# A change to a kernel

A Trainium2 kernel in raw Bass. Each change is traced through the code before it is run; then its result is given, and at the end why.

## The inputs

The reference program's inputs, by name, type and shape:

~~~text
x: float32 [12500, 128]
src: int32 [212500]
dst: int32 [212500]
edge_weight: float32 [212500]
L0_gnn_W1: float32 [128, 64]
L0_gnn_a_src1: float32 [64]
L0_gnn_a_dst1: float32 [64]
L0_gnn_b1: float32 [64]
L0_gnn_W2: float32 [64, 128]
L0_gnn_a_src2: float32 [128]
L0_gnn_a_dst2: float32 [128]
L0_gnn_b2: float32 [128]
L1_gnn_Wq: float32 [128, 128]
L1_gnn_bq: float32 [128]
L1_gnn_Wk: float32 [128, 128]
L1_gnn_bk: float32 [128]
L1_gnn_Wv: float32 [128, 128]
L1_gnn_bv: float32 [128]
L1_gnn_Wskip: float32 [128, 128]
L1_gnn_bskip: float32 [128]
L1_gnn_Wo: float32 [128, 128]
L1_gnn_bo: float32 [128]
L1_gnn_g1: float32 [128]
L1_gnn_b1: float32 [128]
L1_gnn_Wf1: float32 [128, 512]
L1_gnn_bf1: float32 [512]
L1_gnn_Wf2: float32 [512, 128]
L1_gnn_bf2: float32 [128]
L1_gnn_g2: float32 [128]
L1_gnn_b2: float32 [128]
L2_gnn_Wm: float32 [257, 128]
L2_gnn_bm: float32 [128]
L2_gnn_W1: float32 [256, 128]
L2_gnn_b1: float32 [128]
L2_gnn_W2: float32 [128, 128]
L2_gnn_b2: float32 [128]
~~~

## The kernel

This version passes the check below. Parts that the changes do not touch are left out, as marked.

~~~python
import concourse.bass as bass
from concourse import mybir
from contextlib import ExitStack
P = 128
G = 16
GE = G * P
SLOTS = 3
RING = 6
QUAD = 4
QUADS = G // QUAD
NT = 125
BANK = 512
BIG = 1e30
C_IN = 128
HID = 64
# ... lines 16 to 38 left out
    where, at = {}, 0
# ... lines 40 to 43 left out
def build(nc, t, out):
    fp32, i32 = mybir.dt.float32, mybir.dt.int32
    ALU, ACT, AX = mybir.AluOpType, mybir.ActivationFunctionType, mybir.AxisListType
    DVE_ONLY, SP_ONLY = (mybir.EngineType.DVE,), (mybir.EngineType.SP,)
    ds = bass.ds
    N = t["x"].shape[0]
    E = t["src"].shape[0]
    NCH, NG = chunk_counts(E)
# ... lines 52 to 54 left out
    _, CONST = constants()
# ... lines 56 to 74 left out
    whole = Phase()
    def dram(name, shape, dt=fp32):
        return nc.dram_tensor(name, shape, dt, kind="Internal").ap()
    def sbuf(ctx, name, shape, dt=fp32):
        return ctx.enter_context(nc.sbuf_tensor(f"{name}_{ctx.number}", list(shape), dt))
    def psum(ctx, name, shape):
        return ctx.enter_context(nc.psum_tensor(f"{name}_{ctx.number}", list(shape), fp32))
    def sem(ctx, name):
        ctx.semaphores.append(nc.alloc_semaphore(f"{name}_{ctx.number}"))
        return ctx.semaphores[-1]
    def wait(eng, semaphore, value):
        if not isinstance(value, int) or value > 0:
            eng.wait_ge(semaphore, value)
# ... lines 88 to 94 left out
    def over_partitions(ap, n):
        return bass.AP(ap.tensor, ap.offset, [[0, n], *[list(d) for d in ap.ap]])
# ... lines 97 to 107 left out
        def __init__(self, eng, semaphore, past=None):
# ... lines 109 to 129 left out
    win_base = dram("win_base", (NCH,), i32)
# ... lines 131 to 136 left out
    x3 = dram("x3", (N, C_IN))
    h1_T = dram("h1_T", (C_IN, N))
    q_rows = dram("q_rows", (NW, C_IN))
    kv_rows = dram("kv_rows", (N, 2 * C_IN))
    h2_T = dram("h2_T", (C_IN, N))
# ... lines 142 to 145 left out
    src_idx = sbuf(whole, "src_idx", [P, NCH], i32)
    def const(name, rows=P, cols=None):
# ... lines 148 to 153 stand in the diff
    def halves_of(S):
# ... lines 155 to 193 left out
    def gat_weights(ctx, w, a_src, a_dst, k_in, k_out):
        return dict(
            w=sbuf(ctx, "w", [k_in, k_out]), w_T=sbuf(ctx, "w_T", [k_out, k_in]),
# ... lines 197 to 212 stand in the diff
        TURNS = N // TURN
        TILES = NCH // P
        SMALL = TILES % WIDE or WIDE
        GROUPS = [range(0, SMALL)] + [range(a, a + WIDE) for a in range(SMALL, TILES, WIDE)]
        UNITS = [(group, part) for group in range(len(GROUPS)) for part in range(3)]
# ... lines 218 to 221 left out
        with Phase() as ctx:
# ... lines 223 to 250 left out
                sem(ctx, n) for n in ("w_turned", "w_T_copied", "wa_ready", "weights_ready"))
# ... lines 252 to 258 left out
                sem(ctx, n) for n in ("steps", "group_ready", "unit_turned", "unit_ready", "edges_stored", "rest_stored"))
# ... lines 260 to 264 left out
            with nc.Block() as block:
# ... lines 266 to 271 left out
                    def load_x(i):
                        move_rows(sp, x[i % 3], turn_rows(t["x"], i), x_in[i % 3])
# ... lines 274 to 276 left out
                        def load(to, ap):
                            loads_of[n] += 16
                            sp.dma_start(to, ap).then_inc(edges_in[n], 16)
# ... lines 280 to 436 left out
                def _(pe):
# ... lines 438 to 455 left out
                    def turn_unit(u):
                        n, part = UNITS[u]
# ... lines 458 to 468 left out
                            turn_unit(unit_of_turn[i])
# ... lines 470 to 480 stand in the diff
            parts = buffers("parts", 2, NT, WIDE, 2, HID)
            scores = buffers("scores", 2, NT, WIDE, 2)
            w_T_ps = psum(ctx, "w_T_ps", [C_IN, HID])
# ... lines 484 to 491 stand in the diff
                                      "src_ready", "dst_turned", "dst_copied"))
            cols = lambda n: slice(n * TURN, (n + 1) * TURN)
            there = lambda n: 0 <= n < TURNS
# ... lines 495 to 504 stand in the diff
                        move_rows(sp, turn_rows(table1, n), rows[n % 3], stored[n % 3])
                    for m in range(3):
                        sp.wait_ge(stored[m], ROWS_MOVED * len(range(m, TURNS, 3)))
                @block.vector
                def _(dve):
                    for m in range(3):
                        last = nc.vector.memset(rows[m][:, :, HID + 1:ROW1], 1.0)
# ... lines 512 to 520 stand in the diff
                        dve.wait_ge(den_ready, n + 1)
                        nc.vector.reciprocal(rden[n % 2][:], rden[n % 2][:]).then_inc(rden_ready, 1)
                        dve.wait_ge(rden_ready, n + 1)
                        wait(dve, stored[n % 3], ROWS_MOVED * (n // 3))
# ... lines 525 to 528 left out
                    def times(n):
                        dve.wait_ge(h_ready, n + 1)
                        h = rows[n % 3][:, :, 0:HID]
                        nc.vector.tensor_tensor(parts[n % 2][:], spread(h, [ROW1, WIDE], [0, 2], [1, HID]),
                                                spread(to_scores[:], [0, WIDE], [HID, 2], [1, HID]), ALU.mult).then_inc(parts_ready, 1)
                    def score(n):
                        wait(dve, src_ready, n - 1)
# ... lines 536 to 545 stand in the diff
                @block.scalar
                def _(act):
# ... lines 548 to 557 left out
                    for k in range(TURNS + 2):
# ... lines 559 to 562 left out
                        if there(k - 2):
# ... lines 564 to 570 stand in the diff
                        for s in range(WIDE):
# ... lines 572 to 584 left out
                    last.then_inc(to_scores_made, 1)
                    for k in range(TURNS + 1):
                        if there(k + 1):
# ... lines 588 to 595 stand in the diff
        for d in range(HD):
            load(to[d * HEADS:(d + 1) * HEADS, :], bass.AP(ap.tensor, ap.offset + d * n, [[HD * n, HEADS], [1, n]]))
    class Rows:
        def __init__(self, ctx, name, eps):
            buffers = lambda n, *shape: [sbuf(ctx, f"{name}_{n}{m}", list(shape)) for m in range(2)]
# ... lines 601 to 624 left out
        def act_scale(self, act, n, to, rows, kind=ACT.Identity):
            act.wait_ge(self.shift_ready, n + 1)
            for s in range(WIDE):
                last = nc.scalar.activation(to[:, s, :], rows[:, s, :], kind,
                                            bias=self.shift[n % 2][:, s:s + 1], scale=self.rstd[n % 2][:, s:s + 1])
            return last
    def nodes_third():
        TURNS = N // TURN
# ... lines 633 to 639 stand in the diff
            b_v_raw = sbuf(ctx, "b_v_raw", [NT, C_IN])
# ... lines 641 to 647 stand in the diff
# ... lines 648 to 652 left out
# ... lines 653 to 661 stand in the diff
# ... lines 662 to 665 left out
            with nc.Block() as block:
                @block.sync
# ... lines 668 to 677 stand in the diff
                    load(w_v_raw[:], t["L1_gnn_Wv"])
# ... lines 679 to 704 left out
                def _(pool):
                    over_tiles = lambda row: spread(row, [0, WIDE], [1, C_IN])
                    def shift_x(n):
                        pool.wait_ge(x_in[n % 3], ROWS_MOVED * (n // 3 + 1))
                        nc.gpsimd.tensor_tensor(x[n % 3][:], x[n % 3][:], over_tiles(bias[:]), ALU.add).then_inc(x_shifted, 1)
# ... lines 710 to 716 stand in the diff
# ... lines 717 to 721 left out
                def _(dve):
# ... lines 723 to 728 stand in the diff
# ... lines 729 to 762 left out
                def _(act):
# ... lines 764 to 772 left out
                    for k in range(-1, TURNS + 1):
# ... lines 774 to 779 left out
                        if there(k + 1):
                            wait(act, turned, k)
                            norm.act_scale(act, k + 1, y[(k + 1) % 2], xn[(k + 1) % 3], ACT.Relu).then_inc(y_ready, 1)
# ... lines 783 to 789 stand in the diff
                            last = nc.tensor.matmul(conv[s], of_tile(acc[0:ROW1, 0, cols(n)], s), w_gat[:], start=True, stop=True)
# ... lines 791 to 852 left out
        def load(self, sp, g, slot):
            H, mine = self.heads, self.structure_in[slot]
            wait(sp, self.shifted, g - SLOTS + 1)
            sp.wait_ge(self.begun, 1)
            rows = chunk_starts(g) if H == 1 else seg_start[ds(g * G, G), :, :].rearrange("c h e -> (c h) e")
            sp.dma_start(self.start[slot][:], rows).then_inc(mine, 16)
            sp.dma_start(self.end[slot][:, 0:P - 1], rows[:, 1:P]).then_inc(mine, 16)
            sp.dma_start(self.one[slot][:], over_partitions(one_seg[ds(g * G, G)], H)).then_inc(mine, 16)
# ... lines 861 to 949 left out
    def load_bases(base, c, n, engines):
        _, values = nc.values_load_multi_w_load_instructions(
            base[0:1, ds(c, n)], engines=engines, min_val=0, max_val=N,
            skip_runtime_bounds_check_because="a dst, or N for padding")
        return values
    def edges_gat(first):
        with Phase() as ctx:
# ... lines 957 to 961 left out
            base = sbuf(ctx, "base", [1, NCH], i32)
# ... lines 963 to 969 left out
            copied = sem(ctx, "copied")
            window = psum(ctx, "window", [P, QUADS, QUAD, P])
            fixed_in = sem(ctx, "fixed_in")
            first, steps = sem(ctx, "first"), sem(ctx, "steps")
            distance, hot_ready, summed, added = (sem(ctx, n) for n in ("distance", "hot_ready", "summed", "added"))
            AFTER = {1: "score", 3: "last", 5: "running", 7: "shift", 11: "scales", 14: "weights"}
            with nc.Block() as block:
                @block.sync
                def _(sp):
                    sp.dma_start(local[:], dst_local).then_inc(fixed_in, 16)
                    sp.dma_start(copies[:], last_local).then_inc(fixed_in, 16)
# ... lines 981 to 985 left out
                    def body(g, slot):
                        sm.load(sp, g, slot)
                        if first:
                            ap = chunk_starts(g)
# ... lines 990 to 995 stand in the diff
# ... lines 996 to 998 left out
                def _(dve):
# ... lines 1000 to 1009 left out
                    def pick(c, k, slot, at):
                        return nc.vector.scalar_tensor_tensor(
                            picked[:, k % 2, :], iota, local[:, ds(c, 1)], acc[:, 1, ds(at, P)],
                            ALU.is_equal, ALU.mult, accum_out=dst_score[slot][:, k:k + 1])
                    done = [0]
                    def pick_first(c0, slot):
                        for q in range(0, G, 4):
                            at = load_bases(base, c0 + q, 4, DVE_ONLY)
                            for k in range(q, q + 4):
                                done[0] += 1
                                pick(c0 + k, k, slot, at[k - q]).then_inc(first, 1)
                                dve.wait_ge(first, done[0])
                    def add(g, slot, k, at):
                        if k % QUAD == 0:
                            dve.wait_ge(summed, g * QUADS + (k // QUAD + 1))
                        wait(dve, added, g * G + k)
                        win = acc[0:ROW1, 0, ds(at, P)]
                        nc.vector.scalar_tensor_tensor(win, win, sm.rescale[slot][0:ROW1, k:k + 1], window[0:ROW1, k // QUAD, k % QUAD, :],
                                                       ALU.mult, ALU.add).then_inc(added, 1)
# ... lines 1029 to 1120 left out
    def edges_transformer():
        PAIR = 2
        PAIRS = G // PAIR
        with Phase() as ctx:
# ... lines 1125 to 1130 left out
            BASES = 6
# ... lines 1132 to 1141 left out
                sem(ctx, n) for n in ("steps", "distance", "hot_ready", "hot_T_turned", "hot_T_ready",
                                      "q_expanded", "multiplied"))
# ... lines 1144 to 1148 left out
            with nc.Block() as block:
                @block.sync
                def _(sp):
                    def load_base(g):
                        wait(sp, added, (g - BASES + 1) * G)
                        sp.dma_start(base[:, g % BASES * G:(g % BASES + 1) * G], win_base[g * G:(g + 1) * G].rearrange("(a c) -> a c", a=1)
                                     ).then_inc(base_in[g % BASES], 16)
# ... lines 1156 to 1176 left out
                        load_q(g, 0)
# ... lines 1178 to 1183 stand in the diff
                @block.vector
# ... lines 1185 to 1368 left out
    def nodes_fourth():
        TURNS = N // TURN
# ... lines 1371 to 1387 stand in the diff
            n1, xs, y, zs = (buffers(n, 2, NT, WIDE, C_IN) for n in ("n1", "xs", "y", "zs"))
            norm1, norm2, norm3 = (Rows(ctx, n, eps) for n in ("norm1", "norm2", "norm3"))
            bank = [psum(ctx, f"bank{n}", [P, BANK]) for n in range(8)]
            by_tile = lambda b: b[0:NT, 0:WIDE * C_IN].rearrange("p (s c) -> p s c", s=WIDE)
# ... lines 1392 to 1401 stand in the diff
             zs_ready, zs_copied) = (sem(ctx, n) for n in (
# ... lines 1403 to 1408 left out
            with nc.Block() as block:
# ... lines 1410 to 1425 stand in the diff
                    load(b_ff1[:], t["L1_gnn_bf1"].rearrange("(j k) -> k j", k=P))
# ... lines 1427 to 1475 left out
                def _(dve):
# ... lines 1477 to 1481 left out
                    def normalise(n):
                        dve.wait_ge(inverted, n + 1)
                        wait(dve, projected, n - 1)
# ... lines 1485 to 1491 stand in the diff
                    normalise(0)
                    dve.wait_ge(folded, 2)
# ... lines 1494 to 1529 left out
                def _(act):
# ... lines 1531 to 1554 left out
                    for k in range(STEPS):
# ... lines 1556 to 1575 left out
                        if there(k - 3):
# ... lines 1577 to 1583 stand in the diff
                    nc.tensor.matmul(bank[0][:, 2 * C_IN:3 * C_IN], w_skip_T[:], w_out_raw[:], start=True, stop=False)
                    nc.tensor.matmul(bank[0][:, 2 * C_IN:3 * C_IN], ident, ident, start=False, stop=True)
                    nc.tensor.matmul(bank[0][:, 3 * C_IN:3 * C_IN + 1], w_out_raw[:], b_skip[:], start=True, stop=True).then_inc(folded, 1)
# ... lines 1587 to 1659 left out
    def edges_max():
        with Phase() as ctx:
# ... lines 1662 to 1664 left out
# ... lines 1665 to 1671 stand in the diff
            COLUMNS = 3
# ... lines 1673 to 1675 left out
            fixed_in = sem(ctx, "fixed_in")
            local_in, start_in = ([sem(ctx, f"{n}{m}") for m in range(SLOTS)] for n in ("local_in", "start_in"))
            messages, scanned, turned_ready, max_ready, hot_ready, summed, added = (
                sem(ctx, n) for n in ("messages", "scanned", "turned_ready", "max_ready", "hot_ready", "summed", "added"))
            BACK = 5
            def steps(eng, step):
# ... lines 1682 to 1684 left out
# ... lines 1685 to 1691 stand in the diff
                        wait(sp, scanned, (g - SLOTS + 1) * QUADS)
# ... lines 1693 to 1699 stand in the diff
                @block.vector
                def _(dve):
# ... lines 1702 to 1708 stand in the diff
# ... lines 1709 to 1716 left out
                        if three_back:
# ... lines 1718 to 1721 left out
# ... lines 1722 to 1728 stand in the diff
                                win = acc[:, 0, ds(at[k], P)]
                                nc.vector.tensor_tensor(win, win, window[:, (g * QUADS + j) % COLUMNS, k, :], ALU.add).then_inc(added, 1)
                    steps(dve, step)
                @block.scalar
                def _(act):
# ... lines 1734 to 1739 left out
                    steps(act, step)
# ... lines 1741 to 1747 stand in the diff
# ... lines 1748 to 1772 left out
                    steps(pe, step)
# ... lines 1774 to 1793 stand in the diff
# ... lines 1794 to 1796 left out
            with nc.Block() as block:
                @block.sync
                def _(sp):
                    def load_z(n):
                        sp.dma_start(z_T[n % 3][:], h2_T[:, cols(n)]).then_inc(z_in[n % 3], 16)
# ... lines 1802 to 1816 stand in the diff
                    load_x(2)
# ... lines 1818 to 1829 left out
                    for m in range(3):
                        sp.wait_ge(x_stored[m], ROWS_MOVED * len(range(m, TURNS, 3)))
                    for m in range(2):
# ... lines 1833 to 1846 stand in the diff
                        nc.vector.scalar_tensor_tensor(agg[n % 2][:], dst_ps[n % 2][:, 0:TURN], b_m[:], acc[:, 0, cols(n)], ALU.add, ALU.add
# ... lines 1848 to 1866 left out
# ... lines 1867 to 1873 stand in the diff
                        nc.scalar.activation(hidden[n % 2][:], hidden_ps[n % 2][:, 0:TURN], ACT.Relu, bias=b_1[:]).then_inc(hidden_ready, 1)
                    def scale(n):
                        wait(act, h_stored[n % 2], ROWS_MOVED * (n // 2))
                        norm.act_scale(act, n, h[n % 2], xn[n % 3], ACT.Relu).then_inc(h_ready, 1)
                    for k in range(TURNS + 3):
# ... lines 1879 to 1882 left out
                        if there(k):
# ... lines 1884 to 1890 stand in the diff
                        nc.tensor.matmul(dst_ps[n % 2][:, 0:TURN], w_dst[:], z_T[n % 3][:], start=True, stop=True).then_inc(dst_ready, 1)
# ... lines 1892 to 1902 left out
                    for k in range(-1, TURNS + 1):
# ... lines 1904 to 1910 stand in the diff
                            update(k - 1)
    def edges_mean():
        with Phase() as ctx:
# ... lines 1914 to 1916 left out
            base = sbuf(ctx, "base", [1, NCH], i32)
# ... lines 1918 to 1920 left out
            fixed_in = sem(ctx, "fixed_in")
            local_in = [sem(ctx, f"local_in{m}") for m in range(SLOTS)]
            hot_ready, summed, added = (sem(ctx, n) for n in ("hot_ready", "summed", "added"))
            with nc.Block() as block:
                @block.sync
# ... lines 1926 to 1931 stand in the diff
# ... lines 1932 to 1980 left out
    def nodes_last():
# ... lines 1982 to 1992 stand in the diff
                @block.sync
# ... lines 1994 to 2000 stand in the diff
                        move_rows(sp, turn_rows(out, n), xn[n % 4], stored[n % 4])
# ... lines 2002 to 2061 left out
~~~

## The check

Each version is built for the chip and then run in the instruction-level simulator with its race detector on. The run must end, and the outputs must be finite and agree with the reference within bounds. A version can fail by a data race, a semaphore race, a deadlock, NaN or inf, wrong values, a read of memory that it has not written, or a refusal by the build. The simulator fills memory that was never written with NaN and refuses most reads of bytes that still belong to an earlier tile. The race detector takes semaphore waits and drains, with what follows from them, as order. Queue order serves between TensorE's matmuls and transposes, except in the row-tile case below; on another engine it does not order a compute instruction's write after an earlier compute instruction's read, whatever the distance. It also counts as data races, when nothing orders them, two engines on one PSUM bank and 32-partition quadrant, reads included; two matmuls from different row tiles of one tiling mode into one bank and quadrant; and two Pool instructions in which different Q7 cores both read or both write the same 16 partitions, the cores being counted from each operand's start partition. A wait on an engine's compute instruction covers its earlier compute instructions. Most reads of SBUF or PSUM bytes last written under another tensor's name are refused, padding included.

## Change 1, to the kernel above

~~~diff
--- before.py
+++ after.py
@@ -148,6 +148,50 @@
         at, n = CONST[name]
         return consts[0:rows, at:at + (cols or n)]
     ident, iota, ones = const("ident"), const("iota"), const("ones")
+    WIDE = 4
+    TURN = WIDE * NT
+    assert N % TURN == 0
+    def turn_rows(table, i):
+        return table[i * TURN:(i + 1) * TURN, :].rearrange("(p s) c -> p s c", s=WIDE)
+    SHARED = NT // 16 * 16
+    ROWS_MOVED = 2 * 16
+    def move_rows(eng, to, from_, semaphore):
+        eng.dma_start(to[0:SHARED], from_[0:SHARED]).then_inc(semaphore, 16)
+        eng.dma_start(to[SHARED:NT], from_[SHARED:NT]).then_inc(semaphore, 16)
+    def by_feature(ap):
+        return ap.rearrange("(f a) -> f a", a=1)
+    ahead_w = sbuf(whole, "ahead_w", [P, 3 * C_IN + 4])
+    ahead_x = sbuf(whole, "ahead_x", [P, WIDE * C_IN])
+    ahead_rows = ahead_x[0:NT, :].rearrange("p (s c) -> p s c", s=WIDE)
+    ahead_columns = ahead_x[:, 0:TURN]
+    ahead_in = {n: sem(whole, f"ahead_in_{n}") for n in ("second", "third", "fourth", "fifth")}
+    first_in = {n: sem(whole, f"first_in_{n}") for n in ("third", "fourth", "fifth", "last")}
+    def load_ahead(sp, stage):
+        load = lambda to, ap: sp.dma_start(to, ap).then_inc(ahead_in[stage], 16)
+        if stage == "second":
+            load(ahead_w[0:HID, 0:C_IN], t["L0_gnn_W2"])
+            load(ahead_w[:, C_IN:C_IN + 1], by_feature(t["L0_gnn_a_src2"]))
+            load(ahead_w[:, C_IN + 1:C_IN + 2], by_feature(t["L0_gnn_a_dst2"]))
+            load(ahead_w[0:NT, 2 * C_IN:2 * C_IN + HID], over_partitions(t["L0_gnn_b1"], NT))
+        elif stage == "third":
+            load(ahead_w[0:HID, 0:C_IN], t["L0_gnn_W2"])
+            load(ahead_w[0:NT, C_IN:2 * C_IN], over_partitions(t["L0_gnn_b2"], NT))
+            move_rows(sp, ahead_rows, turn_rows(t["x"], 0), first_in[stage])
+        elif stage == "fourth":
+            load(ahead_w[:, 0:C_IN], t["L1_gnn_Wo"])
+            load(ahead_w[:, C_IN:2 * C_IN], t["L1_gnn_Wskip"])
+            load(ahead_w[:, 3 * C_IN:3 * C_IN + 1], by_feature(t["L1_gnn_bskip"]))
+            load(ahead_w[:, 3 * C_IN + 1:3 * C_IN + 2], by_feature(t["L1_gnn_bo"]))
+            sp.dma_start(ahead_columns, h1_T[:, 0:TURN]).then_inc(first_in[stage], 16)
+        elif stage == "fifth":
+            load(ahead_w[:, 0:C_IN], t["L2_gnn_Wm"][0:C_IN, :])
+            load(ahead_w[:, C_IN:2 * C_IN], t["L2_gnn_W1"][0:C_IN, :])
+            load(ahead_w[0:NT, 2 * C_IN:3 * C_IN], over_partitions(t["L2_gnn_b2"], NT))
+            load(ahead_w[:, 3 * C_IN:3 * C_IN + 1], by_feature(t["L2_gnn_bm"]))
+            load(ahead_w[:, 3 * C_IN + 1:3 * C_IN + 2], by_feature(t["L2_gnn_b1"]))
+            sp.dma_start(ahead_columns, h2_T[:, 0:TURN]).then_inc(first_in[stage], 16)
+        else:
+            move_rows(sp, ahead_rows, turn_rows(x3, 0), first_in[stage])
     def turns_of(S):
         assert N % (NT * S) == 0
         return N // (NT * S)
@@ -197,16 +241,6 @@
             a=sbuf(ctx, "a", [k_out, 2]), w_T_ps=psum(ctx, "w_T_ps", [k_out, k_in]),
             wa_ps=psum(ctx, "wa_ps", [k_in, 2]), to_dst=sbuf(ctx, "to_dst", [k_in, P]),
             to_src=sbuf(ctx, "to_src", [k_in, k_out + 1]), loads=((w, a_src, a_dst)))
-    WIDE = 4
-    TURN = WIDE * NT
-    assert N % TURN == 0
-    def turn_rows(table, i):
-        return table[i * TURN:(i + 1) * TURN, :].rearrange("(p s) c -> p s c", s=WIDE)
-    SHARED = NT // 16 * 16
-    ROWS_MOVED = 2 * 16
-    def move_rows(eng, to, from_, semaphore):
-        eng.dma_start(to[0:SHARED], from_[0:SHARED]).then_inc(semaphore, 16)
-        eng.dma_start(to[SHARED:NT], from_[SHARED:NT]).then_inc(semaphore, 16)
     def of_tile(columns, s):
         return columns[:, s:TURN:WIDE]
     def prepare_and_first():
@@ -470,11 +504,9 @@
     def nodes_second():
         TURNS = N // TURN
         with Phase() as ctx:
-            w = sbuf(ctx, "w", [HID, C_IN])
+            w, a, bias = ahead_w[0:HID, 0:C_IN], ahead_w[:, C_IN:C_IN + 2], ahead_w[0:NT, 2 * C_IN:2 * C_IN + HID]
             w_T = sbuf(ctx, "w_T", [C_IN, HID])
-            a = sbuf(ctx, "a", [C_IN, 2])
             to_scores = sbuf(ctx, "to_scores", [NT, 2, HID])
-            bias = sbuf(ctx, "bias", [NT, HID])
             buffers = lambda name, n, *shape: [sbuf(ctx, f"{name}{m}", list(shape)) for m in range(n)]
             rden = buffers("rden", 2, NT, WIDE)
             rows = buffers("rows", 3, NT, WIDE, ROW1)
@@ -484,8 +516,8 @@
             to_scores_ps = psum(ctx, "to_scores_ps", [NT, 2, HID])
             sums_ps, dst_ps = ([psum(ctx, f"{n}{m}", [P, BANK]) for m in range(2)] for n in ("sums_ps", "dst_ps"))
             sums_of = lambda n: sums_ps[n % 2][0:NT, 0:WIDE * ROW1].rearrange("p (s c) -> p s c", s=WIDE)
-            weights_in, bias_in, w_turned, w_T_copied, to_scores_made, weights_ready, ones_set = (
-                sem(ctx, n) for n in ("weights_in", "bias_in", "w_turned", "w_T_copied", "to_scores_made", "weights_ready", "ones_set"))
+            w_turned, w_T_copied, to_scores_made, weights_ready, ones_set = (
+                sem(ctx, n) for n in ("w_turned", "w_T_copied", "to_scores_made", "weights_ready", "ones_set"))
             stored = [sem(ctx, f"stored{m}") for m in range(3)]
             turned, den_ready, rden_ready, divided, h_ready, parts_ready, scores_ready, src_ready, dst_turned, dst_copied = (
                 sem(ctx, n) for n in ("turned", "den_ready", "rden_ready", "divided", "h_ready", "parts_ready", "scores_ready",
@@ -495,10 +527,6 @@
             with nc.Block() as block:
                 @block.sync
                 def _(sp):
-                    sp.dma_start(w[:], t["L0_gnn_W2"]).then_inc(weights_in, 16)
-                    sp.dma_start(a[:, 0:1], t["L0_gnn_a_src2"].rearrange("(k a) -> k a", a=1)).then_inc(weights_in, 16)
-                    sp.dma_start(a[:, 1:2], t["L0_gnn_a_dst2"].rearrange("(k a) -> k a", a=1)).then_inc(weights_in, 16)
-                    sp.dma_start(bias[:], over_partitions(t["L0_gnn_b1"], NT)).then_inc(bias_in, 16)
                     sp.wait_ge(ones_set, 1)
                     for n in range(TURNS):
                         sp.wait_ge(src_ready, n + 1)
@@ -512,9 +540,7 @@
                     last.then_inc(ones_set, 1)
                     dve.wait_ge(w_turned, 1)
                     nc.vector.tensor_copy(w_T[:], w_T_ps[:]).then_inc(w_T_copied, 1)
-                    dve.wait_ge(to_scores_made, 1)
-                    nc.vector.tensor_copy(to_scores[:], to_scores_ps[:]).then_inc(weights_ready, 1)
-                    dve.wait_ge(bias_in, 16)
+                    dve.wait_ge(ahead_in["second"], 64)
                     def divide(n):
                         dve.wait_ge(turned, n + 1)
                         nc.vector.tensor_scalar(rden[n % 2][:], sums_of(n)[:, :, HID + 1], EPS_SM, None, ALU.add).then_inc(den_ready, 1)
@@ -536,10 +562,13 @@
                         wait(dve, dst_turned, n - 1)
                         dve.wait_ge(parts_ready, n + 1)
                         nc.vector.tensor_reduce(scores[n % 2][:], parts[n % 2][:], axis=AX.X, op=ALU.add).then_inc(scores_ready, 1)
-                    dve.wait_ge(weights_ready, 1)
                     for k in range(TURNS + 1):
                         if there(k):
                             divide(k)
+                        if k == 0:
+                            dve.wait_ge(to_scores_made, 1)
+                            nc.vector.tensor_copy(to_scores[:], to_scores_ps[:]).then_inc(weights_ready, 1)
+                            dve.wait_ge(weights_ready, 1)
                         if there(k - 1):
                             times(k - 1)
                             score(k - 1)
@@ -564,7 +593,7 @@
                             put_dst(k - 2)
                 @block.tensor
                 def _(pe):
-                    pe.wait_ge(weights_in, 48)
+                    pe.wait_ge(ahead_in["second"], 64)
                     nc.tensor.transpose(w_T_ps[:], w[:], ident[0:HID, 0:HID]).then_inc(w_turned, 1)
                     def turn_sums(n):
                         wait(pe, divided, n - 1)
@@ -588,8 +617,6 @@
                             turn_sums(k + 1)
                         if there(k - 1):
                             turn_dst(k - 1)
-    def by_feature(ap):
-        return ap.rearrange("(f a) -> f a", a=1)
     def head_major_to_dim_major(ap):
         return spread(ap, [1, HD], [HD, HEADS])
     def load_by_dim(load, to, ap, n):
@@ -633,7 +660,7 @@
         QKV = 3 * C_IN
         with Phase() as ctx:
             w_gat = sbuf(ctx, "w_gat", [ROW1, C_IN + 1])
-            bias = sbuf(ctx, "bias", [NT, C_IN])
+            w_raw, bias = ahead_w[0:HID, 0:C_IN], ahead_w[0:NT, C_IN:2 * C_IN]
             w_qkv = sbuf(ctx, "w_qkv", [C_IN, QKV])
             b_qkv = sbuf(ctx, "b_qkv", [NT, QKV])
             w_v_raw = sbuf(ctx, "w_v_raw", [C_IN, C_IN])
@@ -641,7 +668,8 @@
             eps = sbuf(ctx, "eps", [NT, 1])
             buffers = lambda name, n, *shape: [sbuf(ctx, f"{name}{m}", list(shape)) for m in range(n)]
             rden = buffers("rden", 2, NT, WIDE)
-            x, xn = (buffers(n, 3, NT, WIDE, C_IN) for n in ("x", "xn"))
+            xn = buffers("xn", 3, NT, WIDE, C_IN)
+            x = [ahead_rows, *buffers("x", 2, NT, WIDE, C_IN)]
             y, q = (buffers(n, 2, NT, WIDE, C_IN) for n in ("y", "q"))
             kv = buffers("kv", 2, NT, WIDE, 2 * C_IN)
             h_T = buffers("h_T", 2, C_IN, TURN)
@@ -653,9 +681,9 @@
             CONV = C_IN + 1
             conv = [conv_ps[0:NT, s // 2, s % 2 * CONV:(s % 2 + 1) * CONV] for s in range(WIDE)]
             dens = spread(conv_ps[0:NT, 0, C_IN:CONV], [BANK, 2], [CONV, 2])
-            weights_in, gat_in, gat_set, gat_ready, weights_ready = (
-                sem(ctx, n) for n in ("weights_in", "gat_in", "gat_set", "gat_ready", "weights_ready"))
-            x_in, x_stored = ([sem(ctx, f"{n}{m}") for m in range(3)] for n in ("x_in", "x_stored"))
+            weights_in, gat_set, gat_ready, weights_ready = (sem(ctx, n) for n in ("weights_in", "gat_set", "gat_ready", "weights_ready"))
+            x_in = [first_in["third"], *(sem(ctx, f"x_in{m}") for m in (1, 2))]
+            x_stored = [sem(ctx, f"x_stored{m}") for m in range(3)]
             h_stored, q_stored, kv_stored = ([sem(ctx, f"{n}{m}") for m in range(2)] for n in ("h_stored", "q_stored", "kv_stored"))
             (convolved, den_ready, rden_ready, x_shifted, xn_ready, y_ready, turned, h_ready, q_projected, kv_projected, q_copied, q_ready,
              kv_ready) = (sem(ctx, n) for n in ("convolved", "den_ready", "rden_ready", "x_shifted", "xn_ready", "y_ready",
@@ -668,10 +696,6 @@
                 def _(sp):
                     def load_x(n):
                         move_rows(sp, x[n % 3], turn_rows(t["x"], n), x_in[n % 3])
-                    sp.wait_ge(gat_set, 1)
-                    sp.dma_start(w_gat[0:HID, 0:C_IN], t["L0_gnn_W2"]).then_inc(gat_in, 16)
-                    sp.dma_start(bias[:], over_partitions(t["L0_gnn_b2"], NT)).then_inc(gat_in, 16)
-                    load_x(0)
                     load = lambda to, ap: sp.dma_start(to, ap).then_inc(weights_in, 16)
                     load(w_qkv[:, 0:C_IN], t["L1_gnn_Wq"])
                     load(w_qkv[:, C_IN:2 * C_IN], t["L1_gnn_Wk"])
@@ -710,7 +734,7 @@
                     def add_bias(n):
                         pool.wait_ge(q_copied, n + 1)
                         nc.gpsimd.tensor_tensor(q[n % 2][:], q[n % 2][:], over_tiles(b_qkv[:, 0:C_IN]), ALU.add).then_inc(q_ready, 1)
-                    pool.wait_ge(gat_in, 32)
+                    pool.wait_ge(ahead_in["third"], 32)
                     shift_x(0)
                     shift_x(1)
                     pool.wait_ge(weights_ready, 1)
@@ -723,6 +747,8 @@
                     nc.vector.memset(eps[:], EPS_LN)
                     nc.vector.memset(w_gat[:], 0.0).then_inc(gat_set, 1)
                     dve.wait_ge(gat_set, 1)
+                    dve.wait_ge(ahead_in["third"], 32)
+                    nc.vector.tensor_copy(w_gat[0:HID, 0:C_IN], w_raw)
                     nc.vector.tensor_copy(w_gat[:, C_IN:C_IN + 1], ident[0:ROW1, ROW1 - 1:ROW1]).then_inc(gat_ready, 1)
                     def new_x(n):
                         dve.wait_ge(convolved, n + 1)
@@ -783,7 +809,6 @@
                 @block.tensor
                 def _(pe):
                     pe.wait_ge(gat_ready, 1)
-                    pe.wait_ge(gat_in, 32)
                     def convolve(n):
                         wait(pe, xn_ready, n)
                         for s in range(WIDE):
@@ -990,6 +1015,7 @@
                             by_head = bass.AP(ap.tensor, ap.offset, [list(ap.ap[0]), [0, HEADS], list(ap.ap[1])])
                             sp.dma_start(seg_start[ds(g * G, G), :, :], by_head).then_inc(copied, 16)
                     groups_loop(sp, body)
+                    load_ahead(sp, "second" if first else "third")
                     if first:
                         sp.wait_ge(copied, 16 * (2 + NG))
                 @block.gpsimd
@@ -1178,6 +1204,7 @@
                     groups_loop(sp, body)
                     for j in range(1, QUADS):
                         load_q(NG - 1, j)
+                    load_ahead(sp, "fourth")
                 @block.gpsimd
                 def _(pool):
                     gathers.run(pool, summed, PAIRS, kv_rows)
@@ -1371,17 +1398,17 @@
         STEPS = TURNS + 3
         with Phase() as ctx:
             KF = FF // P
-            w_out_raw, w_skip_raw, w_skip_T, w_out, w_res, w_src = (
-                sbuf(ctx, n, [C_IN, C_IN]) for n in ("w_out_raw", "w_skip_raw", "w_skip_T", "w_out", "w_res", "w_src"))
+            w_out_raw, w_skip_raw, b_skip, b_out = (ahead_w[:, a:a + n] for a, n in ((0, C_IN), (C_IN, C_IN), (3 * C_IN, 1), (3 * C_IN + 1, 1)))
+            w_skip_T, w_out, w_res, w_src = (sbuf(ctx, n, [C_IN, C_IN]) for n in ("w_skip_T", "w_out", "w_res", "w_src"))
             w_ff1 = sbuf(ctx, "w_ff1", [C_IN, FF])
             w_ff2 = sbuf(ctx, "w_ff2", [P, KF, C_IN])
             b_ff1 = sbuf(ctx, "b_ff1", [P, KF])
-            b_skip, b_out, b_res, b_ff2, gain1, shift1 = (
-                sbuf(ctx, n, [C_IN, 1]) for n in ("b_skip", "b_out", "b_res", "b_ff2", "gain1", "shift1"))
+            b_res, b_ff2, gain1, shift1 = (sbuf(ctx, n, [C_IN, 1]) for n in ("b_res", "b_ff2", "gain1", "shift1"))
             gain2, shift2 = (sbuf(ctx, n, [NT, C_IN]) for n in ("gain2", "shift2"))
             eps = sbuf(ctx, "eps", [NT, 1])
             buffers = lambda name, n, *shape: [sbuf(ctx, f"{name}{m}", list(shape)) for m in range(n)]
-            h_T, conv, r_T, out2_T = (buffers(n, b, C_IN, TURN) for n, b in (("h_T", 3), ("conv", 2), ("r_T", 2), ("out2_T", 2)))
+            h_T = [ahead_columns, *buffers("h_T", 2, C_IN, TURN)]
+            conv, r_T, out2_T = (buffers(n, 2, C_IN, TURN) for n in ("conv", "r_T", "out2_T"))
             sum2_T, hn_T = (buffers(n, 2, C_IN, TURN) for n in ("sum2_T", "hn_T"))
             hidden = buffers("hidden", 2, P, KF, TURN)
             x, xn = (buffers(n, 3, NT, WIDE, C_IN) for n in ("x", "xn"))
@@ -1392,10 +1419,10 @@
             r_T_ps, back_ps, ff2_ps = (bank[n][:, 0:TURN] for n in (1, 3, 6))
             ff1_ps = [bank[n][:, 0:TURN] for n in (4, 5)]
             r_ps, zs_ps, sum2_ps = by_tile(bank[2]), by_tile(bank[5]), by_tile(bank[7])
-            fold_in, weights_in, eps_set, folded, folded_copied = (
-                sem(ctx, n) for n in ("fold_in", "weights_in", "eps_set", "folded", "folded_copied"))
+            weights_in, eps_set, folded, folded_copied = (sem(ctx, n) for n in ("weights_in", "eps_set", "folded", "folded_copied"))
             shifted, inverted = sem(ctx, "shifted"), sem(ctx, "inverted")
-            h_in, x_in, x_stored = ([sem(ctx, f"{n}{m}") for m in range(3)] for n in ("h_in", "x_in", "x_stored"))
+            h_in = [first_in["fourth"], *(sem(ctx, f"h_in{m}") for m in (1, 2))]
+            x_in, x_stored = ([sem(ctx, f"{n}{m}") for m in range(3)] for n in ("x_in", "x_stored"))
             h_stored, z_stored = ([sem(ctx, f"{n}{m}") for m in range(2)] for n in ("h_stored", "z_stored"))
             (conv_ready, projected, r_ready, r_turned, n1_ready, n1_turned, out2_ready, ff1_ready, hidden_ready,
              ff2_ready, sum2_ready, sum2_turned, xs_ready, x_shifted, xs_scaled, xn_ready, y_ready, y_turned, hn_ready,
@@ -1410,16 +1437,10 @@
                 @block.sync
                 def _(sp):
                     load = lambda to, ap: sp.dma_start(to, ap, allow_slow_non_contiguous=True).then_inc(weights_in, 16)
-                    fold = lambda to, ap: sp.dma_start(to, ap).then_inc(fold_in, 16)
-                    fold(w_out_raw[:], t["L1_gnn_Wo"])
-                    fold(w_skip_raw[:], t["L1_gnn_Wskip"])
-                    fold(b_skip[:], by_feature(t["L1_gnn_bskip"]))
-                    fold(b_out[:], by_feature(t["L1_gnn_bo"]))
                     def load_h(n):
                         sp.dma_start(h_T[n % 3][:], h1_T[:, cols(n)]).then_inc(h_in[n % 3], 16)
                     def load_x(n):
                         move_rows(sp, x[n % 3], turn_rows(x1, n), x_in[n % 3])
-                    load_h(0)
                     load(gain1[:], by_feature(t["L1_gnn_g1"]))
                     load(shift1[:], by_feature(t["L1_gnn_b1"]))
                     load(w_ff1[:], t["L1_gnn_Wf1"])
@@ -1485,7 +1506,7 @@
                         nc.vector.tensor_tensor(conv[n % 2][:], acc[:, 0, cols(n)], acc[:, 1, cols(n)], ALU.mult).then_inc(conv_ready, 1)
                     nc.vector.memset(eps[:], EPS_LN).then_inc(eps_set, 1)
                     invert(0)
-                    dve.wait_ge(fold_in, 64)
+                    dve.wait_ge(ahead_in["fourth"], 64)
                     dve.wait_ge(folded, 1)
                     nc.vector.tensor_copy(w_skip_T[:], bank[0][:, 0:C_IN])
                     nc.vector.tensor_copy(w_out[:], bank[0][:, C_IN:2 * C_IN]).then_inc(folded_copied, 1)
@@ -1577,7 +1598,7 @@
                             copy_zs(k - 3)
                 @block.tensor
                 def _(pe):
-                    pe.wait_ge(fold_in, 64)
+                    pe.wait_ge(ahead_in["fourth"], 64)
                     nc.tensor.transpose(bank[0][:, 0:C_IN], w_skip_raw[:], ident)
                     nc.tensor.matmul(bank[0][:, C_IN:2 * C_IN], const("by_dim"), w_out_raw[:], start=True, stop=True).then_inc(folded, 1)
                     pe.wait_ge(folded_copied, 1)
@@ -1665,7 +1686,10 @@
             start = [sbuf(ctx, f"start{n}", [P, GE]) for n in range(SLOTS)]
             edge_w = [sbuf(ctx, f"edge_w{n}", [1, GE]) for n in range(SLOTS)]
             w_edge = sbuf(ctx, "w_edge", [1, C_IN])
-            base = sbuf(ctx, "base", [1, NCH], i32)
+            PART = 13
+            assert NG % PART == 0
+            base = sbuf(ctx, "base", [1, 2 * PART * G], i32)
+            base_in = [sem(ctx, f"base_in{m}") for m in range(2)]
             run_max = [sbuf(ctx, f"run_max{j}", [C_IN, QUAD * P]) for j in range(QUADS)]
             max_rows = [sbuf(ctx, f"max_rows{n}", [P, QUAD, C_IN]) for n in range(2)]
             hot = [sbuf(ctx, f"hot{j}", [P, QUAD, P]) for j in range(QUADS)]
@@ -1685,7 +1709,13 @@
             with nc.Block() as block:
                 @block.sync
                 def _(sp):
-                    sp.dma_start(base[:], win_base.rearrange("(a c) -> a c", a=1)).then_inc(fixed_in, 16)
+                    def load_base(part):
+                        wait(sp, added, (part - 1) * PART * G)
+                        at = part % 2 * PART * G
+                        sp.dma_start(base[:, at:at + PART * G], win_base[part * PART * G:(part + 1) * PART * G].rearrange("(a c) -> a c", a=1)
+                                     ).then_inc(base_in[part % 2], 16)
+                    load_base(0)
+                    load_base(1)
                     sp.dma_start(w_edge[:], t["L2_gnn_Wm"][2 * C_IN:2 * C_IN + 1, :]).then_inc(fixed_in, 16)
                     def body(g, slot):
                         load_edges(sp, g, slot, last_at, last_local, local_in, hot_ready)
@@ -1693,7 +1723,10 @@
                         edges = ds(g * GE, GE)
                         sp.dma_start(start[slot][:], over_partitions(start_row[edges], P)).then_inc(start_in[slot], 16)
                         sp.dma_start(edge_w[slot][:], over_partitions(weight_row[edges], 1)).then_inc(start_in[slot], 16)
+                        if g % PART == PART // 2 and PART < g < NG - PART:
+                            load_base(g // PART + 1)
                     groups_loop(sp, body)
+                    load_ahead(sp, "fifth")
                 @block.gpsimd
                 def _(pool):
                     gathers.run(pool, messages, QUADS, zs_rows)
@@ -1702,7 +1735,6 @@
                     nc.vector.memset(run_max[QUADS - 1][:, QUAD * P - 1:QUAD * P], -BIG).then_inc(begun, 1)
                     nc.vector.memset(acc[:, 0, :], 0.0).then_inc(begun, 1)
                     dve.wait_ge(begun, 2)
-                    dve.wait_ge(fixed_in, 32)
                     def step(now, one_back, two_back, three_back, four_back, five_back):
                         if now:
                             g, slot, j = now
@@ -1722,7 +1754,9 @@
                             one_hots(hot[j][:], last_at[slot][:, j * QUAD:(j + 1) * QUAD]).then_inc(hot_ready, 1)
                         if five_back:
                             g, slot, j = five_back
-                            at = load_bases(base, g * G + j * QUAD, QUAD, DVE_ONLY)
+                            if j == 0 and g % PART == 0:
+                                dve.wait_ge(base_in[g // PART % 2], 16 * (g // PART // 2 + 1))
+                            at = load_bases(base, g % (2 * PART) * G + j * QUAD, QUAD, DVE_ONLY)
                             dve.wait_ge(summed, g * QUADS + (j + 1))
                             for k in range(QUAD):
                                 wait(dve, added, g * G + (j * QUAD + k))
@@ -1741,7 +1775,7 @@
                 @block.tensor
                 def _(pe):
                     pe.wait_ge(begun, 1)
-                    pe.wait_ge(fixed_in, 32)
+                    pe.wait_ge(fixed_in, 16)
                     def step(now, one_back, two_back, three_back, four_back, five_back):
                         if now:
                             g, slot, j = now
@@ -1774,20 +1808,21 @@
     def nodes_fifth():
         TURNS = N // TURN
         with Phase() as ctx:
-            w_dst, w_self, w_agg, w_2 = (sbuf(ctx, n, [C_IN, C_IN]) for n in ("w_dst", "w_self", "w_agg", "w_2"))
-            b_m, b_1 = (sbuf(ctx, n, [C_IN, 1]) for n in ("b_m", "b_1"))
-            b_2 = sbuf(ctx, "b_2", [NT, C_IN])
+            w_dst, w_self, b_2 = (ahead_w[0:rows, m * C_IN:(m + 1) * C_IN] for m, rows in enumerate((C_IN, C_IN, NT)))
+            b_m, b_1 = (ahead_w[:, 3 * C_IN + m:3 * C_IN + m + 1] for m in range(2))
+            w_agg, w_2 = (sbuf(ctx, n, [C_IN, C_IN]) for n in ("w_agg", "w_2"))
             eps = sbuf(ctx, "eps", [NT, 1])
             buffers = lambda name, n, *shape: [sbuf(ctx, f"{name}{m}", list(shape)) for m in range(n)]
-            z_T = buffers("z_T", 3, C_IN, TURN)
+            z_T = [ahead_columns, *buffers("z_T", 2, C_IN, TURN)]
             x, xn = (buffers(n, 3, NT, WIDE, C_IN) for n in ("x", "xn"))
             agg, hidden = (buffers(n, 2, C_IN, TURN) for n in ("agg", "hidden"))
             h = buffers("h", 2, NT, WIDE, C_IN)
             norm = Rows(ctx, "norm", eps)
             dst_ps, hidden_ps, node_ps = ([psum(ctx, f"{n}{m}", [P, BANK]) for m in range(2)] for n in ("dst_ps", "hidden_ps", "node_ps"))
             rows_of = lambda n: node_ps[n % 2][0:NT, :].rearrange("p (s c) -> p s c", s=WIDE)
-            dst_in, weights_in, bias_in, eps_set = (sem(ctx, n) for n in ("dst_in", "weights_in", "bias_in", "eps_set"))
-            z_in, x_in, x_stored = ([sem(ctx, f"{n}{m}") for m in range(3)] for n in ("z_in", "x_in", "x_stored"))
+            weights_in, eps_set = (sem(ctx, n) for n in ("weights_in", "eps_set"))
+            z_in = [first_in["fifth"], *(sem(ctx, f"z_in{m}") for m in (1, 2))]
+            x_in, x_stored = ([sem(ctx, f"{n}{m}") for m in range(3)] for n in ("x_in", "x_stored"))
             h_stored = [sem(ctx, f"h_stored{m}") for m in range(2)]
             dst_ready, shifted, agg_ready, hidden_turned, hidden_ready, updated, x_shifted, xn_ready, h_ready = (
                 sem(ctx, n) for n in ("dst_ready", "shifted", "agg_ready", "hidden_turned", "hidden_ready", "updated",
@@ -1802,15 +1837,9 @@
                     def load_x(n):
                         move_rows(sp, x[n % 3], turn_rows(x2, n), x_in[n % 3])
                     load = lambda to, ap: sp.dma_start(to, ap).then_inc(weights_in, 16)
-                    sp.dma_start(w_dst[:], t["L2_gnn_Wm"][0:C_IN, :]).then_inc(dst_in, 16)
-                    load_z(0)
-                    sp.dma_start(b_m[:], by_feature(t["L2_gnn_bm"])).then_inc(bias_in, 16)
-                    load(w_self[:], t["L2_gnn_W1"][0:C_IN, :])
                     load(w_agg[:], t["L2_gnn_W1"][C_IN:2 * C_IN, :])
                     load_z(1)
                     load_x(0)
-                    sp.dma_start(b_1[:], by_feature(t["L2_gnn_b1"])).then_inc(bias_in, 16)
-                    sp.dma_start(b_2[:], over_partitions(t["L2_gnn_b2"], NT)).then_inc(bias_in, 16)
                     load(w_2[:], t["L2_gnn_W2"])
                     load_z(2)
                     load_x(1)
@@ -1833,14 +1862,14 @@
                         sp.wait_ge(h_stored[m], ROWS_MOVED * len(range(m, TURNS, 2)))
                 @block.gpsimd
                 def _(pool):
-                    pool.wait_ge(bias_in, 48)
+                    pool.wait_ge(ahead_in["fifth"], 80)
                     for n in range(TURNS):
                         pool.wait_ge(x_in[n % 3], ROWS_MOVED * (n // 3 + 1))
                         nc.gpsimd.tensor_tensor(x[n % 3][:], x[n % 3][:], spread(b_2[:], [0, WIDE], [1, C_IN]), ALU.add).then_inc(x_shifted, 1)
                 @block.vector
                 def _(dve):
                     nc.vector.memset(eps[:], EPS_LN).then_inc(eps_set, 1)
-                    dve.wait_ge(bias_in, 48)
+                    dve.wait_ge(ahead_in["fifth"], 80)
                     def aggregate(n):
                         dve.wait_ge(dst_ready, n + 1)
                         wait(dve, hidden_turned, n - 1)
@@ -1867,7 +1896,7 @@
                 @block.scalar
                 def _(act):
                     act.wait_ge(eps_set, 1)
-                    act.wait_ge(bias_in, 48)
+                    act.wait_ge(ahead_in["fifth"], 80)
                     def relu_hidden(n):
                         act.wait_ge(hidden_turned, n + 1)
                         wait(act, updated, n - 1)
@@ -1884,7 +1913,7 @@
                             relu_hidden(k)
                 @block.tensor
                 def _(pe):
-                    pe.wait_ge(dst_in, 16)
+                    pe.wait_ge(ahead_in["fifth"], 80)
                     def times_w_dst(n):
                         pe.wait_ge(z_in[n % 3], 16 * (n // 3 + 1))
                         wait(pe, shifted, n - 1)
@@ -1904,7 +1933,7 @@
                         if there(k + 1):
                             times_w_dst(k + 1)
                         if k == 0:
-                            pe.wait_ge(weights_in, 48)
+                            pe.wait_ge(weights_in, 32)
                         if there(k):
                             hidden_layer(k)
                         if there(k - 1):
@@ -1926,6 +1955,7 @@
                 def _(sp):
                     sp.dma_start(base[:], win_base.rearrange("(a c) -> a c", a=1)).then_inc(fixed_in, 16)
                     groups_loop(sp, lambda g, slot: load_edges(sp, g, slot, local, dst_local, local_in, hot_ready))
+                    load_ahead(sp, "last")
                 @block.gpsimd
                 def _(pool):
                     gathers.run(pool, summed, QUADS, h3_rows)
@@ -1982,11 +2012,13 @@
         TURNS = N // TURN
         with Phase() as ctx:
             buffers = lambda name, n, *shape: [sbuf(ctx, f"{name}{m}", list(shape)) for m in range(n)]
-            x, xn = (buffers(n, 4, NT, WIDE, C_IN) for n in ("x", "xn"))
+            xn = buffers("xn", 4, NT, WIDE, C_IN)
+            x = [ahead_rows, *buffers("x", 3, NT, WIDE, C_IN)]
             rcount = buffers("rcount", 3, NT, WIDE)
             sums_ps = [psum(ctx, f"sums_ps{m}", [P, WIDE, C_IN]) for m in range(3)]
             count_ps = [psum(ctx, f"count_ps{m}", [P, WIDE]) for m in range(3)]
-            x_in, stored = ([sem(ctx, f"{n}{m}") for m in range(4)] for n in ("x_in", "stored"))
+            x_in = [first_in["last"], *(sem(ctx, f"x_in{m}") for m in (1, 2, 3))]
+            stored = [sem(ctx, f"stored{m}") for m in range(4)]
             turned, count_ready, rcount_ready, out_ready = (sem(ctx, n) for n in ("turned", "count_ready", "rcount_ready", "out_ready"))
             cols = lambda n: slice(n * TURN, (n + 1) * TURN)
             with nc.Block() as block:
@@ -1994,7 +2026,7 @@
                 def _(sp):
                     def load_x(n):
                         move_rows(sp, x[n % 4], turn_rows(x3, n), x_in[n % 4])
-                    for n in range(4):
+                    for n in range(1, 4):
                         load_x(n)
                     for n in range(TURNS):
                         sp.wait_ge(out_ready, n + 1)
~~~

### Trace

1. Hunks in order.
- Module level: `turn_rows`, `move_rows` and `by_feature` move up. New `ahead_w` [128, 388], `ahead_x` [128, 512], semaphores `ahead_in` and `first_in`, and `load_ahead`.
- `nodes_second`: `w`, `a`, `bias` become slices of `ahead_w`; `weights_in` and `bias_in` go; the `to_scores` copy moves into trip k=0.
- `nodes_third`: `w_raw` and `bias` are slices; `x[0]` is `ahead_rows`; `x_in[0]` is `first_in["third"]`; DVE copies `w_raw` into `w_gat`; `gat_in` goes.
- `edges_gat`: SP runs `load_ahead(sp, "second" if first else "third")` after `groups_loop`.
- `edges_transformer`: `load_ahead(sp, "fourth")`. `nodes_fourth`: slices, `h_T[0]`, `h_in[0]`.
- `edges_max`: `base` becomes two halves of 13 groups with `base_in`; `load_ahead(sp, "fifth")`; `fixed_in` 32 becomes 16.
- `nodes_fifth`, `edges_mean`, `nodes_last`: slices, first tiles, and the "last" load.

2. Do the increments of each stage meet its waits? Second: four loads of 16 make 64, and DVE and PE wait `ahead_in["second"], 64`. Third: two loads make 32, and pool and DVE wait 32. Fourth: four make 64, waited as 64. Fifth: five make 80, waited as 80. The first tiles count apart: `move_rows` gives 32, which is `ROWS_MOVED * (0 // 3 + 1)`; one column load gives 16. All waits are for the full total, as the Trainium skill's DMA page asks (only the full count means that all the data landed). The counts agree, provided that each stage is really issued.

3. Do the slices overlap within a stage? Second: columns 0:128 on 64 rows, 128, 129, and 256:320 on 125 rows. Third: 0:128 and 128:256. Fourth: 0:128, 128:256, 384, 385. Fifth: 0:128, 128:256, 256:384, 384, 385. All are disjoint and below 388. The consumers take the same columns: `w_dst, w_self, b_2` are m=0,1,2 and `b_m, b_1` are 384 and 385. Every operand starts at partition 0.

4. `nodes_second`: can the moved `to_scores` copy stall? At k=0 DVE runs `divide(0)`, which needs `turned` 1 from PE, and `w_T_copied` was issued before that. Then it waits `to_scores_made`, copies, and waits `weights_ready` before `times(0)` at k=1. The printed PE lines before `to_scores_made` need `w_T_copied` only. PE lines 599 to 611 or so are left out; nothing printed makes a cycle.

5. `nodes_third`, `w_gat`: DVE does the memset with `gat_set`, waits for it, waits `ahead_in["third"], 32`, copies `w_raw` to rows 0:64, columns 0:128, then writes column 128 with `gat_ready`. PE waits `gat_ready, 1`; a wait on an engine's compute instruction covers its earlier compute instructions, so both copies are ordered before the matmul. Everything here hangs on the third stage's two loads having been issued.

6. Who issues stage "third"? Only `load_ahead(sp, "second" if first else "third")` in `edges_gat`. Question: what is `first` there? The function is `def edges_gat(first):`, yet its body has `first, steps = sem(ctx, "first"), sem(ctx, "steps")`. That rebinds the parameter to a semaphore handle before the blocks are built. The handle is the same name used in `pick(c0 + k, k, slot, at[k - q]).then_inc(first, 1)` and `dve.wait_ge(first, done[0])`, so the rebinding is real. The nested SP function is a closure over that one variable and sees the semaphore in both calls.

7. Follow both calls. Call with a true argument: `first` is a handle, an object and thus true by ordinary Python rules; "second" is issued and `ahead_in["second"]` reaches 64. `nodes_second` runs. Call with a false argument: line 968 or so rebinds `first` to a fresh handle, again true. The expression yields "second" again: `ahead_in["second"]` goes to 128, `ahead_w` gets the stage-two bytes once more, and `ahead_in["third"]` and `first_in["third"]` stay at 0.

8. Would the older code have exposed this? Its printed uses of `if first:` guard the copy into `seg_start` and the wait `copied, 16 * (2 + NG)`. With a true handle in the second call, the same heads' rows are copied again and their increments are waited for. That is repeated work with unchanged values, so nothing in the printed lines contradicts the reading. Here, however, the choice decides which loads exist.

9. Meeting point: in `nodes_third`, DVE reaches `dve.wait_ge(ahead_in["third"], 32)` with the value 0, and no other line increments that semaphore. Pool stops at `pool.wait_ge(ahead_in["third"], 32)`. PE waits `gat_ready`, which DVE never gives. The removed block (`sp.dma_start(w_gat[0:HID, 0:C_IN], ...)`, `load_x(0)`) no longer supplies the data. Every schedule stalls there, before any wrong byte is read.

10. `edges_max`, the base ring. Parts 0 and 1 load at once. At g=19, 19 % 13 = 6 and 13 < 19, so `load_base(2)` waits `added` 1*13*16 = 208, meaning groups 0 to 12 are added; it overwrites half 0. DVE at g=26 waits `base_in[0]`, 16 * (26 // 13 // 2 + 1) = 32. The last load is at g = NG-20, which is below NG-13, and fills part NG/13 - 1. SP at g=19 waits on older groups only, so no cycle arises. `fixed_in` now has the one `w_edge` load, matching 16.

11. Later stages: "fourth", "fifth" and "last" are named as literals, so the rebinding does not touch them. `h1_T`, `h2_T` and `x3` are written one node stage earlier; x3's stores are waited for by the printed loop over `x_stored`, while those of h1_T and h2_T lie in left-out lines.

12. Space: `whole` grows by 1552 + 2048 = 3600 bytes per partition, and several phases give back tiles, `edges_max` its long `base`. The totals cannot be formed from the printed lines, so a refusal by the build stays a small possibility.

13. Weighing: the only certain fault is step 7's. The stage "third" loads are never issued because `first` holds a semaphore, and vector and Pool in `nodes_third` wait for ever. The ring, the counts and the slices hold. The forecast is a deadlock in `nodes_third`, with a space refusal as a distant alternative.

Verdict before the run: it deadlocks (chance of passing: 4 in 100).

### Result

The version deadlocked.

~~~text
DeadlockException: Deadlock detected!
simulate(): machine quiescent with 56 timeline(s) still parked — deadlock:
  core 0 I-97340: parked on SemWait { wait: SyncWait { sync_type: semaphore, id: 251, ant_name: Some("xn_ready_6"), wait_mode: sem_ge_imm, wait_value: Some(1), wait_reg: None }, receive_overhead_ns: 0 }
  core 0 I-97670: parked on SemWait { wait: SyncWait { sync_type: semaphore, id: 101, ant_name: Some("ahead_in_third_1"), wait_mode: sem_ge_imm, wait_value: Some(32), wait_reg: None }, receive_overhead_ns: 8 }
  core 0 I-97777: parked on SemWait { wait: SyncWait { sync_type: semaphore, id: 101, ant_name: Some("ahead_in_third_1"), wait_mode: sem_ge_imm, wait_value: Some(32), wait_reg: None }, receive_overhead_ns: 7 }
  core 0 I-98555: parked on SemWait { wait: SyncWait { sync_type: semaphore, id: 228, ant_name: Some("norm_var_ready_6"), wait_mode: sem_ge_imm, wait_value: Some(1), wait_reg: None }, receive_overhead_ns: 8 }
[cut]
~~~

## Trying a fix

Steps 6, 7 and 9 found it: two parked waits on `ahead_in_third_1` want 32, the two loads that the second `edges_gat` call never issues. The stage must be chosen before `first` is rebound; the older `if first:` guards keep their passing behaviour. The message is cut.

~~~diff
--- before.py
+++ after.py
@@ -979,4 +979,5 @@
         return values
     def edges_gat(first):
+        ahead_stage = "second" if first else "third"
         with Phase() as ctx:
             begun = sem(ctx, "begun")
@@ -1016,5 +1017,5 @@
                             sp.dma_start(seg_start[ds(g * G, G), :, :], by_head).then_inc(copied, 16)
                     groups_loop(sp, body)
-                    load_ahead(sp, "second" if first else "third")
+                    load_ahead(sp, ahead_stage)
                     if first:
                         sp.wait_ge(copied, 16 * (2 + NG))
~~~

`ahead_stage` reads the parameter while it is still the flag, so the second call issues "third": two loads give 32 in `ahead_in`, and `move_rows` gives 32 in `first_in`. No space or semaphore is added. The remaining risk is a fault that the deadlock hid in `nodes_third` or a later stage, such as an unordered reuse of `ahead_x` or the base ring in `edges_max`. Their printed counts agree, so a pass is likely. Chance of passing: 84 in 100.

The patched version passed the check.

The run confirms that the stage loads once the flag is read before the rebinding; the patched version was not run on a chip. The patch cures the fault and gives up no part of the change. The printed `if first:` guards still see the semaphore, so the `seg_start` copies and their wait could be mended too. The call sites are left out, so the try's "second `edges_gat` call" is likely only.

## Why change 1 failed

The deciding rule comes from the code: a wait needs its increments. Before the change `nodes_third` issued its own loads on `gat_in` and its own `load_x(0)`, so in the printed lines no load that it needed hung on the rebound name.

A chip would hang too, since the Trainium skill's page on debugging hangs lists unsatisfiable semaphore waits as a cause; not run there.

The trace in hindsight. Steps 6 and 7 decided it.

The main argument holds, but two side remarks are false and one is loose. Step 1 calls the moved helpers module level, though they stand inside `build`. Step 4 says that the printed PE lines before `to_scores_made` need `w_T_copied` only, though the waits printed there are `pe.wait_ge(ahead_in["second"], 64)` and, inside `turn_sums`, `wait(pe, divided, n - 1)`, and no PE wait on `w_T_copied` is printed. Step 7 places the rebinding only loosely, at line 968 or so; it is line 973 before the change and 998 after it.

The call sites of `edges_gat` are left out, so two calls, one with a false argument, were inferred. Step 8's "unchanged values" rested on unprinted lines as well, and steps 4 and 11 named lines left out. The first result settles step 12's doubt, as the build was accepted. The patched version, which alters only how the stage is chosen, settles the base ring, the slices and step 4's order for this check.

To carry over. When a change makes a name of an enclosing function choose what is issued, check whether that function rebinds the name before the closure reads it, and that each semaphore waited for is really incremented.
